# A change to a kernel

A Trainium2 kernel in Tile. Each change is traced through the code before it is run; then its result is given, and at the end why.

## The inputs

The reference program's inputs, by name, type and shape:

~~~text
L0_attn_x: float32 [4, 2048, 512]
L0_attn_ln_g: float32 [512]
L0_attn_ln_b: float32 [512]
L0_attn_W_qkv: float32 [512, 1536]
L0_attn_b_qkv: float32 [1536]
L0_attn_W_gate: float32 [512, 512]
L0_attn_b_gate: float32 [512]
L0_attn_W_proj: float32 [512, 512]
L0_attn_b_proj: float32 [512]
L0_ffn_U1: float32 [512, 128]
L0_ffn_V1: float32 [128, 2048]
L0_ffn_b1: float32 [2048]
L0_ffn_U2: float32 [2048, 128]
L0_ffn_V2: float32 [128, 512]
L0_ffn_b2: float32 [512]
~~~

## The kernel

This version passes the check below.

~~~python
from contextlib import ExitStack
import concourse.bass as bass
import concourse.tile as tile
from concourse import mybir
from concourse._compat import with_exitstack
from concourse.masks import make_identity, make_upper_triangular
F32 = mybir.dt.float32
I32 = mybir.dt.int32
AF = mybir.ActivationFunctionType
ALU = mybir.AluOpType
AX = mybir.AxisListType
P = 128
EPS = 1e-5
@with_exitstack
def tile_linear_attention_block(
    ctx: ExitStack,
    tc: tile.TileContext,
    x: bass.AP,
    ln_g: bass.AP,
    ln_b: bass.AP,
    w_qkv: bass.AP,
    b_qkv: bass.AP,
    w_gate: bass.AP,
    b_gate: bass.AP,
    w_proj: bass.AP,
    b_proj: bass.AP,
    u1: bass.AP,
    v1: bass.AP,
    b1: bass.AP,
    u2: bass.AP,
    v2: bass.AP,
    b2: bass.AP,
    out: bass.AP,
):
    nc = tc.nc
    B, T, D = x.shape
    DH = 32
    H = D // DH
    NK = D // P
    HG = P // DH
    FF = v1.shape[1]
    NF = FF // P
    R = u1.shape[1]
    NJ = 4
    NP = 2
    BT = NP * P
    NC = B * T // P
    SEQ = T // P
    assert D == 512 and R == P and T % (NJ * P) == 0
    xf = x.flatten_outer_dims()
    of = out.flatten_outer_dims()
    const = ctx.enter_context(tc.tile_pool(name="const", bufs=1))
    xp = ctx.enter_context(tc.tile_pool(name="xp", bufs=12))
    work = ctx.enter_context(tc.tile_pool(name="work", bufs=1))
    psum = ctx.enter_context(tc.tile_pool(name="psum", bufs=1, space=bass.MemoryType.PSUM))
    dram = ctx.enter_context(tc.tile_pool(name="dram", bufs=1, space=bass.MemoryType.DRAM))
    def bank(name):
        return psum.tile([P, 512], F32, tag="bank", bufs=6, name=name)
    x_of = {}
    def load_x(c):
        t = xp.tile([P, D], F32, tag="x", name=f"x_{c}")
        nc.sync.dma_start(t, xf[bass.ts(c, P), :])
        x_of[c] = t
    def columns(src, n, name, queue):
        t = const.tile([P, n], F32, tag=name, name=name)
        queue.dma_start(t, src.rearrange("(k p) -> p k", p=P))
        return t
    def weights(src, name):
        k, n = src.shape[0] // P, src.shape[1]
        t = const.tile([P, k, n], F32, tag=name, name=name)
        step = max(1, k // 4)
        pieces = []
        for c in range(0, k, step):
            pieces.append(
                lambda c=c: nc.sync.dma_start(
                    t[:, c : c + step, :],
                    src[c * P : (c + step) * P, :].rearrange("(k p) n -> p k n", p=P),
                )
            )
        return t, pieces
    def load(pieces):
        for piece in pieces:
            piece()
    def row(src, tag, bufs, name, queue):
        t = work.tile([1, D], F32, tag=tag, bufs=bufs, name=name)
        queue.dma_start(t, src.unsqueeze(0))
        return t
    load_x(0)
    bg_one = row(b_gate, "a", 4, "bg_one", nc.scalar)
    bp_one = row(b_proj, "oT", 1, "bp_one", nc.scalar)
    b2_one = row(b2, "back", 1, "b2_one", nc.scalar)
    b_col = columns(ln_b, NK, "b_col", nc.scalar)
    g_col = columns(ln_g, NK, "g_col", nc.scalar)
    B11, B21, B22, T4, T1, T2, T3 = range(7)
    B12 = T3
    NH = NK // 2
    wgv = const.tile([P, 7, NH, D], F32, tag="wgv", name="wgv")
    wqk = const.tile([P, 7, NH, D], F32, tag="wqk", name="wqk")
    def load_half(t, slot, src, half, col):
        for k in range(NH):
            at = (half * NH + k) * P
            nc.sync.dma_start(t[:, slot, k, :], src[at : at + P, col : col + D])
    load_half(wgv, B11, w_gate, 0, 0)
    load_half(wgv, B21, w_gate, 1, 0)
    for c in range(1, NJ):
        load_x(c)
    load_half(wgv, B12, w_qkv, 0, 2 * D)
    load_half(wgv, B22, w_qkv, 1, 2 * D)
    load_half(wqk, B11, w_qkv, 0, 0)
    load_half(wqk, B21, w_qkv, 1, 0)
    bqkv_one = [row(b_qkv[bass.ts(n, D)], "a", 4, f"bqkv_one_{n}", nc.sync) for n in range(3)]
    load_half(wqk, B12, w_qkv, 0, D)
    load_half(wqk, B22, w_qkv, 1, D)
    for c in range(NJ, 2 * NJ):
        load_x(c)
    wp = const.tile([P, NK, D], F32, tag="wp", name="wp")
    for g in range(NK):
        halves = w_proj[bass.ts(g, P), :].rearrange("(two p) n -> two p n", two=2)
        for half in range(2):
            at = (half ^ (g % 2)) * (P // 2)
            nc.sync.dma_start(wp[at : at + P // 2, g, :], halves[half])
    b1_col = columns(b1, NF, "b1_col", nc.sync)
    u1_sb, pieces = weights(u1, "u1_sb")
    load(pieces)
    v1_sb, pieces = weights(v1, "v1_sb")
    load(pieces)
    u2_sb, pieces = weights(u2, "u2_sb")
    load(pieces)
    v2_sb, pieces = weights(v2, "v2_sb")
    load(pieces)
    def rows(t, slots):
        return [t[:, slot, k, :] for slot in slots for k in range(NH)]
    rows_of = [rows(wqk, (B11, B21)), rows(wqk, (B12, B22)), rows(wgv, (B12, B22))]
    rows_gate = rows(wgv, (B11, B21))
    ident = const.tile([P, P], F32, tag="ident", name="ident")
    make_identity(nc, ident)
    causal = const.tile([P, P], F32, tag="causal", name="causal")
    make_upper_triangular(nc, causal, val=1.0, diag=True)
    keep = const.tile([P, NK, P + 1], F32, tag="keep", name="keep")
    nc.gpsimd.memset(keep, 1.0)
    nc.gpsimd.memset(keep[:, :, 0:1], 0.0)
    eps_col = const.tile([P, 1], F32, tag="eps_col", name="eps_col")
    nc.gpsimd.memset(eps_col, EPS)
    first_root = const.tile([P, 1], F32, tag="first_root", name="first_root")
    nc.scalar.activation(first_root, eps_col, AF.Sqrt)
    def new_moments(name):
        return work.tile([P, NJ, nc.vector.BN_AGGR_DIM], F32, tag="mv", bufs=5, name=name)
    def moments(src, mv, j):
        st = work.tile([P, nc.vector.BN_STATS_DIM], F32, tag="st", bufs=3, name="st")
        nc.vector.bn_stats(st, src)
        nc.vector.bn_aggr(mv[:, j, :], st)
    def inverse_root(v, tag, name):
        n = v.shape[-1]
        sd = work.tile([P, 2 * NJ], F32, tag="sd", bufs=2, name=f"sd_{name}")[:, 0:n]
        nc.scalar.activation(sd, v, AF.Sqrt)
        rs = work.tile([P, 2 * NJ], F32, tag=tag, bufs=5, name=f"{tag}_{name}")[:, 0:n]
        nc.vector.reciprocal(rs, sd)
        return rs
    def inverse_root_by_steps(v, tag, name):
        n = v.shape[-1]
        rs = work.tile([P, 2 * NJ], F32, tag=tag, bufs=5, name=f"{tag}_{name}")[:, 0:n]
        nc.gpsimd.tensor_scalar(
            rs.bitcast(I32), v.bitcast(I32), -0.5, float(0x5F3759DF), ALU.mult, ALU.add
        )
        t = work.tile([P, 2 * NJ], F32, tag="newton_t", name=f"newton_t_{name}")[:, 0:n]
        for _ in range(3):
            nc.gpsimd.tensor_mul(t, rs, rs)
            nc.gpsimd.tensor_mul(t, t, v)
            nc.gpsimd.tensor_scalar(t, t, -0.5, 1.5, ALU.mult, ALU.add)
            nc.gpsimd.tensor_mul(rs, rs, t)
        return rs
    def variances(n, name):
        return work.tile([P, 2 * NJ], F32, tag="newton_v", bufs=2, name=f"v_{name}")[:, 0:n]
    def normalizer(mean, rs, name, engine):
        n = rs.shape[-1]
        shift = work.tile([P, NJ], F32, tag="shift", bufs=6, name=f"shift_{name}")[:, 0:n]
        engine.tensor_mul(shift, mean, rs)
        engine.tensor_scalar_mul(shift, shift, -1.0)
        return rs, shift
    def normalized(src, norm, j, name):
        t = work.tile([P, D], F32, tag="xn", bufs=2, name=name)
        rs, shift = norm
        nc.scalar.activation(
            t, src, AF.Identity, scale=rs[:, j : j + 1], bias=shift[:, j : j + 1]
        )
        return t
    def features_first(src, name):
        ps = bank(name)
        for k in range(NK):
            nc.tensor.transpose(ps[:, bass.ts(k, P)], src[:, bass.ts(k, P)], ident)
        return ps.rearrange("p (g t) -> p g t", t=P)
    NQ = P // DH
    def blocks(src, name):
        st = work.tile([P, NQ, NK, DH], F32, tag="blocks", bufs=3, name=f"blocks_{name}")
        nc.vector.transpose(
            st.rearrange("p j k t -> p k j t"), src.rearrange("p (k j m) -> p k j m", k=NK, m=DH)
        )
        return st
    back = []
    def transfers_back():
        while back:
            back.pop(0)()
    def turned_in_quarters(src, to, name):
        st = blocks(src, name)
        dr = dram.tile([P, NQ, P], F32, tag="dr", bufs=6, name=f"dr_{name}")
        nc.sync.dma_start(dr, st.rearrange("p j k t -> p j (k t)"))
        transfers_back()
        def read():
            for i in range(NQ):
                nc.sync.dma_start(
                    to[:, i].rearrange("p k t -> p (k t)"),
                    dr[i * DH : (i + 1) * DH].rearrange("m j f -> j m f"),
                )
        back.append(read)
    features = []
    def features_back():
        while features:
            features.pop(0)()
    def turned(src, new_tile, name):
        st = blocks(src, name)
        dr = dram.tile([DH, NQ, NK, NQ, DH], F32, tag="drn", bufs=2, name=f"drn_{name}")
        for i in range(NQ):
            nc.sync.dma_start(
                dr[:, :, :, i, :].rearrange("m j k t -> m (j k) t"),
                st[i * DH : (i + 1) * DH].rearrange("m j k t -> m (j k) t"),
            )
        features.append(
            lambda: nc.sync.dma_start(
                new_tile().rearrange("p k t -> p (k t)"),
                dr.rearrange("m j k i t -> j m (k i t)"),
            )
        )
    first_norm = {}
    def first_norm_factors(chunks, mv):
        n = len(chunks)
        at = slice(chunks[0] % NJ, chunks[-1] % NJ + 1)
        name = str(chunks[0])
        inverse, engine = inverse_root_by_steps, nc.gpsimd
        if chunks[0] < 2 * NJ:
            inverse, engine = inverse_root, nc.vector
        v = variances(2 * n, name)
        engine.tensor_scalar_add(v[:, 0:n], mv[:, at, 1], EPS)
        engine.tensor_scalar(v[:, n:], mv[:, at, 1], 1.0 + EPS, EPS * EPS, ALU.mult, ALU.add)
        rs = inverse(v, "rs_o", name)
        norm = normalizer(mv[:, at, 0], rs[:, n:], f"o{name}", engine)
        back = work.tile([P, NJ], F32, tag="unscale", bufs=2, name=f"unscale_{name}")[:, 0:n]
        engine.tensor_mul(back, rs[:, 0:n], rs[:, n:])
        engine.tensor_mul(back, back, v[:, n:])
        for n, c in enumerate(chunks):
            first_norm[c] = norm, n, back[:, n : n + 1]
    xlT_of = {}
    def normalize_chunk(c):
        norm, n, _ = first_norm[c]
        xl = normalized(x_of[c], norm, n, f"xl_{c}")
        def new_tile():
            if c not in xlT_of:
                xlT_of[c] = work.tile([P, NK, P], F32, tag="xlT", bufs=2, name=f"xlT_{c}")
            return xlT_of[c]
        if c >= NJ + 2:
            return lambda: turned(xl, new_tile, f"xl_{c}")
        return lambda: nc.scalar.copy(new_tile(), features_first(xl, f"ps_xl_{c}"))
    def project(c, w, name):
        ps = bank(name)
        for k in range(NK):
            nc.tensor.matmul(
                ps, xlT_of[c][:, k, :], w[k], start=(k == 0), stop=(k == NK - 1)
            )
        return ps
    def temp(name):
        return work.tile([P, D], F32, tag="tmp", bufs=5, name=name)
    def gate_of(c):
        ps = project(c, rows_gate, f"ps_g_{c}")
        gate = new_gate(c)
        gate_input(c, gate, ps)
        return gate
    def new_gate(c):
        return work.tile([P, D], F32, tag="gate", bufs=2, name=f"gate_{c}")
    def gate_input(c, gate, product):
        nc.vector.scalar_tensor_tensor(gate, product, first_norm[c][2], bg_row, ALU.mult, ALU.add)
    def sigmoid_of(c, gate):
        total = work.tile([P, 1], F32, tag="total", bufs=NJ, name=f"total_{c}")
        nc.scalar.activation(gate, gate, AF.Sigmoid, accum_out=total)
        rg = work.tile([P, 1], F32, tag="rg", bufs=NJ, name=f"rg_{c}")
        return total, rg
    def gate_factor(total, rg):
        nc.vector.tensor_scalar(rg, total, 1.0 / D, EPS, ALU.mult, ALU.add)
        nc.vector.reciprocal(rg, rg)
    def combinations(c):
        a, b = xlT_of[c], xlT_of[c + 1]
        s = work.tile([P, 4, NH, P], F32, tag="combos", name=f"combos_{c}")
        lo, hi = slice(0, NH), slice(NH, NK)
        nc.gpsimd.tensor_add(s[:, 0], b[:, lo], b[:, hi])
        nc.gpsimd.tensor_sub(s[:, 1], s[:, 0], a[:, lo])
        nc.gpsimd.tensor_sub(s[:, 2], a[:, lo], b[:, lo])
        nc.gpsimd.tensor_sub(s[:, 3], a[:, hi], s[:, 1])
        return s
    def half_product(ps, stationary, w, slot, more=False):
        for k in range(NH):
            nc.tensor.matmul(
                ps,
                stationary[:, k, :],
                w[:, slot, k, :],
                start=(k == 0 and not more),
                stop=(k == NH - 1),
                skip_group_check=True,
            )
    def gates_and_values(c, s, meanwhile):
        a, b = xlT_of[c], xlT_of[c + 1]
        lo, hi = slice(0, NH), slice(NH, NK)
        ps1 = bank(f"ps_g_{c}")
        half_product(ps1, a[:, lo], wgv, B11)
        t1 = temp(f"g1_{c}")
        nc.scalar.copy(t1, ps1)
        ps2 = bank(f"ps_gu_{c}")
        half_product(ps2, s[:, 1], wgv, T2)
        u2 = temp(f"gu2_{c}")
        nc.vector.tensor_add(u2, ps2, t1)
        ps5 = bank(f"ps_g_{c + 1}")
        half_product(ps5, s[:, 2], wgv, T3)
        u3 = temp(f"gu3_{c}")
        nc.vector.tensor_add(u3, ps5, u2)
        meanwhile()
        half_product(ps1, a[:, hi], wgv, B21, more=True)
        g0 = new_gate(c)
        gate_input(c, g0, ps1)
        done = [sigmoid_of(c, g0)]
        half_product(ps5, b[:, hi], wgv, T4, more=True)
        g1 = new_gate(c + 1)
        nc.vector.tensor_add(g1, ps5, u2)
        gate_input(c + 1, g1, g1)
        done.append(sigmoid_of(c + 1, g1))
        loaded = work.tile([P, 1], F32, tag="loaded", name=f"loaded_{c}")
        nc.scalar.activation(loaded, eps_col, AF.Gelu_apprx_tanh)
        ps3 = bank(f"ps_gt_{c}")
        half_product(ps3, s[:, 0], wgv, T1)
        t5 = temp(f"g5_{c}")
        nc.vector.tensor_add(t5, ps3, bqkv_row[:, 2 * D : 3 * D])
        ps4 = bank(f"ps_v_{c}")
        half_product(ps4, s[:, 3], wgv, B22)
        v0, v1 = new_values(c), new_values(c + 1)
        nc.vector.tensor_add(v0, ps4, t5)
        nc.gpsimd.tensor_add(v1, u3, t5)
        nc.gpsimd.tensor_add(v0, v0, u2)
        for n, g in enumerate((g0, g1)):
            gate_factor(*done[n])
            gates[c + n] = g, done[n][1]
        values[c], values[c + 1] = v0, v1
    def queries_and_keys(c, s, first=None, factors=None, queries=None, later=None):
        a, b = xlT_of[c], xlT_of[c + 1]
        bq, bkq = bqkv_row[:, 0:D], bqkv_row[:, D : 2 * D]
        def half(ps, stationary, slot, more=False):
            half_product(ps, stationary, wqk, slot, more)
        def square(c, n, t):
            gate, rg = gates[c]
            nc.vector.scalar_tensor_tensor(t, t, 0.0, gate, ALU.max, ALU.mult)
            if n == 0:
                nc.scalar.activation(t, t, AF.Square, scale=rg)
                nc.scalar.activation(t, t, AF.Identity, bias=eps_col)
                return t
            sq = work.tile([P, D], F32, tag="k", bufs=3, name=f"k_{c}")
            nc.scalar.activation(sq, t, AF.Square, scale=rg)
            return sq
        ps1 = bank(f"ps_q_{c}")
        half(ps1, a[:, 0:NH], B11)
        t1 = temp(f"t1_{c}")
        nc.vector.tensor_add(t1, ps1, bq)
        if first:
            first()
        ps2 = bank(f"ps_u2_{c}")
        half(ps2, s[:, 1], T2)
        u2 = temp(f"u2_{c}")
        nc.vector.tensor_add(u2, ps2, t1)
        half(ps1, a[:, NH:NK], B21, more=True)
        if factors:
            factors()
        nc.vector.tensor_add(t1, ps1, bq)
        q0 = square(c, 0, t1)
        if queries:
            queries()
        ps3 = bank(f"ps_t5_{c}")
        half(ps3, s[:, 0], T1)
        t5 = temp(f"t5_{c}")
        nc.vector.tensor_add(t5, ps3, bkq)
        u4 = temp(f"u4_{c}")
        nc.gpsimd.tensor_add(u4, u2, t5)
        qT0 = turn_queries(c, q0)
        ps5 = bank(f"ps_q_{c + 1}")
        half(ps5, s[:, 2], T3)
        u3 = temp(f"u3_{c}")
        nc.vector.tensor_add(u3, ps5, u2)
        if later:
            later()
        ps4 = bank(f"ps_k_{c}")
        half(ps4, s[:, 3], B22)
        nc.vector.tensor_add(u4, ps4, u4)
        k0 = square(c, 1, u4)
        nc.gpsimd.tensor_add(u3, u3, t5)
        half(ps5, b[:, NH:NK], T4, more=True)
        kq0 = turn_keys(c, k0)
        nc.vector.tensor_add(u2, ps5, u2)
        q1 = square(c + 1, 0, u2)
        k1 = square(c + 1, 1, u3)
        transfers_back()
        def second():
            qT1 = turn_queries(c + 1, q1)
            kq1 = turn_keys(c + 1, k1)
            pairs[c + 1] = k1, qT1, kq1
        pairs[c] = k0, qT0, kq0
        return second
    def values_of(c):
        ps = project(c, rows_of[2], f"ps_v_{c}")
        values[c] = v = new_values(c)
        nc.vector.tensor_add(v, ps, bqkv_row[:, 2 * D : 3 * D])
    def new_values(c):
        return work.tile([P, D], F32, tag="v", bufs=3, name=f"v_{c}")
    state = {"S": None, "sums": None, "bank": None}
    def turn_queries(c, q):
        qT = work.tile([P, NQ, NK, DH], F32, tag="qT", bufs=3, name=f"qT_{c}")
        turned_in_quarters(q, qT, f"q_{c}")
        return qT
    def turn_keys(c, k):
        t = work.tile([P, NQ, NK, DH], F32, tag="kq", bufs=2, name=f"kq_{c}")
        turned_in_quarters(k, t, f"k_{c}")
        nc.gpsimd.tensor_scalar_add(k, k, EPS)
        return t
    def new_keys(c):
        kT = work.tile([P, NK, P + 1], F32, tag="kT", bufs=2, name=f"kT_{c}")
        if c % SEQ == 0:
            nc.gpsimd.memset(kT[:, :, 0:1], 0.0)
        else:
            nc.gpsimd.tensor_copy(kT[:, :, 0:1], state["sums"][:, :, P : P + 1])
        return kT
    def keys_of(kT, kq):
        nc.scalar.activation(
            kT[:, :, 1 : P + 1].rearrange("p k (i t) -> p k i t", t=DH),
            kq.rearrange("p i k t -> p k i t"),
            AF.Identity,
            bias=eps_col,
        )
    def sums_of(c, kT, qT):
        sums = work.tile([P, NK, P + 1], F32, tag="sums", name=f"sums_{c}")
        flat = "p g t -> p (g t)"
        nc.vector.tensor_tensor_scan(
            sums.rearrange(flat),
            keep.rearrange(flat),
            kT.rearrange(flat),
            0.0,
            ALU.mult,
            ALU.add,
        )
        state["sums"] = sums
        qs = work.tile([P, NK, P], F32, tag="qsum", name=f"qsum_{c}")
        nc.gpsimd.tensor_mul(
            qs.rearrange("p k (i t) -> p k i t", t=DH),
            qT.rearrange("p i k t -> p k i t"),
            sums[:, :, 1 : P + 1].rearrange("p k (i t) -> p k i t", t=DH),
        )
        return qs
    def scores_of(c, qT, kT):
        ps = [bank(f"ps_a_{c}_{r}") for r in range(HG)]
        for g in range(NK):
            for r in range(HG):
                rows = slice(r * DH, (r + 1) * DH)
                nc.tensor.matmul(
                    ps[r][:, bass.ts(g, P)],
                    kT[rows, g, 1 : P + 1],
                    qT[rows, :, g, :],
                    start=True,
                    stop=True,
                )
        scores = []
        for r in range(HG):
            a = work.tile([P, NK, P], F32, tag="a", bufs=4, name=f"a_{c}_{r}")
            nc.vector.tensor_tensor(
                a,
                ps[r].rearrange("p (g t) -> p g t", t=P),
                causal.unsqueeze(1).to_broadcast([P, NK, P]),
                ALU.mult,
            )
            scores.append(a)
        return scores
    def inverse_denominators(c, qs):
        back = work.tile([P, NK, P], F32, tag="back", name=f"back_{c}")
        nc.vector.transpose(back.rearrange("p g t -> p (g t)"), qs.rearrange("p g t -> p (g t)"))
        den = work.tile([P, H], F32, tag="den", bufs=2, name=f"den_{c}")
        nc.vector.reduce_sum(den, back.rearrange("p g (r d) -> p (g r) d", d=DH), axis=AX.X)
        nc.vector.tensor_scalar_add(den, den, EPS)
        inverse = work.tile([P, H], F32, tag="inverse", bufs=2, name=f"inverse_{c}")
        one, other = (
            t.rearrange("p (two odd i) -> p two odd i", two=2, odd=2) for t in (den, inverse)
        )
        nc.vector.reciprocal(other[:, :, 0], one[:, :, 0])
        lo, hi = slice(0, P // 2), slice(P // 2, P)
        nc.vector.reciprocal(other[lo, :, 1], one[hi, :, 1])
        nc.vector.reciprocal(other[hi, :, 1], one[lo, :, 1])
        den = inverse
        inv = work.tile([P, NK, P], F32, tag="back", name=f"inv_{c}")
        nc.vector.transpose(
            inv.rearrange("p g t -> p (g t)"), den.unsqueeze(2).to_broadcast([P, H, DH])
        )
        return inv
    def numerators_over(c, num, inv):
        oT = work.tile([P, NK, P], F32, tag="oT", name=f"oT_{c}")
        for odd in range(2):
            by_parity = "p (two odd) t -> p two odd t"
            nc.vector.tensor_tensor(
                oT.rearrange(by_parity, odd=2)[:, :, odd],
                num[odd][:, 0 : 2 * P].rearrange("p (two t) -> p two t", t=P),
                inv.rearrange(by_parity, odd=2)[:, :, odd],
                ALU.mult,
            )
        return oT
    def weighted(c, scores, qT, k, v, inv):
        S = state["S"]
        first = c % SEQ == 0
        num = [bank(f"ps_n_{c}"), bank(f"ps_m_{c}")]
        def place(g, r):
            at = r ^ (g % 2 * 2)
            return num[g % 2][at * DH : (at + 1) * DH, bass.ts(g // 2, P)]
        if not first:
            for g in range(NK):
                for r in range(HG):
                    rows = slice(r * DH, (r + 1) * DH)
                    nc.tensor.matmul(
                        place(g, r),
                        S[rows, g, :],
                        qT[rows, :, g, :],
                        start=(g < 2),
                        stop=False,
                        skip_group_check=True,
                    )
        for g in range(NK):
            for r in range(HG):
                h = g * HG + r
                nc.tensor.matmul(
                    place(g, r),
                    v[:, h * DH : (h + 1) * DH],
                    scores[r][:, g, :],
                    start=first and g < 2,
                    stop=True,
                    skip_group_check=True,
                )
        if inv is None:
            return num
        oT = numerators_over(c, num, inv)
        if c % SEQ != SEQ - 1:
            if first:
                state["bank"] = psum.tile([P, 512], F32, tag="S", name=f"ps_S_{c}")
            for g in range(NK):
                for r in range(HG):
                    h = slice((g * HG + r) * DH, (g * HG + r + 1) * DH)
                    nc.tensor.matmul(
                        state["bank"][r * DH : (r + 1) * DH, bass.ts(g, DH)],
                        k[:, h],
                        v[:, h],
                        start=first and g == 0,
                        stop=True,
                        skip_group_check=True,
                    )
            new = work.tile([P, NK, DH], F32, tag="S", bufs=2, name=f"S_{c}")
            nc.vector.tensor_copy(
                new, state["bank"][:, 0 : NK * DH].rearrange("p (g e) -> p g e", e=DH)
            )
            state["S"] = new
        return oT
    def project_out(c, oT, mv):
        ps = bank(f"ps_p_{c}")
        for g in range(NK):
            nc.tensor.matmul(ps, oT[:, g, :], wp[:, g, :], start=(g == 0), stop=(g == NK - 1))
        xt = x_of[c]
        nc.vector.tensor_add(xt, ps, xt)
        moments(xt, mv, c % NJ)
    x2T_of = {}
    def second_norm(chunks, mv):
        at = slice(chunks[0] % NJ, chunks[-1] % NJ + 1)
        name = str(chunks[0])
        v = variances(len(chunks), f"f{name}")
        nc.gpsimd.tensor_scalar_add(v, mv[:, at, 1], EPS)
        rs = inverse_root_by_steps(v, "rs_f", name)
        norm = normalizer(mv[:, at, 0], rs, f"f{name}", nc.gpsimd)
        def normalize(n, c):
            b, j = divmod(c, NP)
            if b not in x2T_of:
                x2T_of[b] = work.tile([P, NP, NQ, NK, DH], F32, tag="x2T", name=f"x2T_{b}")
            xt = x_of[c]
            x2 = normalized(xt, norm, n, f"x2_{c}")
            nc.gpsimd.tensor_add(xt, xt, b2_row)
            to = x2T_of[b][:, j]
            if c < NC - 1:
                turned_in_quarters(x2, to, f"x2_{c}")
                return None
            return lambda: nc.scalar.copy(
                to.rearrange("p i k t -> p k i t"),
                features_first(x2, f"ps_x2_{c}").rearrange("p k (i t) -> p k i t", t=DH),
            )
        return [lambda n=n, c=c: normalize(n, c) for n, c in enumerate(chunks)]
    def feed_forward(b):
        x2T = x2T_of.pop(b)
        held = {"h": {}}
        def down():
            ps = bank(f"ps_P_{b}")[:, 0:BT]
            for k in range(NK):
                nc.tensor.matmul(
                    ps,
                    u1_sb[:, k, :],
                    x2T[:, :, :, k, :].rearrange("p j i t -> p (j i) t"),
                    start=(k == 0),
                    stop=(k == NK - 1),
                )
            if b < NC // NP - 1:
                held["p"] = work.tile([P, BT], F32, tag="pT", name=f"pT_{b}")
            else:
                held["p"] = temp(f"pT_{b}")[:, 0:BT]
            nc.vector.tensor_copy(held["p"], ps)
        def hidden(f):
            ps = bank(f"ps_h_{b}_{f}")[:, 0:BT]
            nc.tensor.matmul(ps, v1_sb[:, 0, bass.ts(f, P)], held["p"], start=True, stop=True)
            h = work.tile([P, BT], F32, tag="h", bufs=3, name=f"h_{b}_{f}")
            nc.scalar.activation(h, ps, AF.Gelu_apprx_tanh, bias=b1_col[:, f : f + 1])
            held["h"][f] = h
        def gather(f):
            nc.tensor.matmul(
                held["q"], u2_sb[:, f, :], held["h"].pop(f), start=(f == 0), stop=(f == NF - 1)
            )
        def both(f):
            if f < NF:
                hidden(f)
            if f == 2:
                held["q"] = psum.tile([P, 512], F32, tag="acc", name=f"ps_Q_{b}")[:, 0:BT]
            if f >= 2:
                gather(f - 2)
            if f == NF + 1:
                held["qs"] = work.tile([P, BT], F32, tag="pT", name=f"qs_{b}")
                nc.vector.tensor_copy(held["qs"], held["q"])
        def up(j):
            c = b * NP + j
            ps = bank(f"ps_u_{c}")
            nc.tensor.matmul(ps, held["qs"][:, bass.ts(j, P)], v2_sb[:, 0, :], start=True, stop=True)
            xt = x_of.pop(c)
            nc.vector.tensor_add(xt, ps, xt)
            nc.sync.dma_start(of[bass.ts(c, P), :], xt)
        return (
            [down]
            + [lambda f=f: both(f) for f in range(NF + 2)]
            + [lambda j=j: up(j) for j in range(NP)]
        )
    rest = []
    def pump(n):
        for _ in range(min(n, len(rest))):
            rest.pop(0)()
    ones = keep[:, 0, 1 : P + 1]
    bg_row = const.tile([P, D], F32, tag="bg_row", name="bg_row")
    bqkv_row = const.tile([P, 3 * D], F32, tag="bqkv_row", name="bqkv_row")
    bp_row = const.tile([P, D], F32, tag="bp_row", name="bp_row")
    b2_row = const.tile([P, D], F32, tag="b2_row", name="b2_row")
    def spread(to, one, name):
        ps = bank(name)
        nc.tensor.matmul(ps, ones[0:1, :], one, start=True, stop=True)
        return lambda: nc.scalar.copy(to, ps)
    offsets = {}
    def offset_terms(n):
        t = offsets[n] = temp(f"offset_{n}")
        nc.vector.tensor_scalar_mul(t, rows_of[n][0], b_col[:, 0:1])
        for k in range(1, NK):
            nc.vector.scalar_tensor_tensor(
                t, rows_of[n][k], b_col[:, k : k + 1], t, ALU.mult, ALU.add
            )
        nc.vector.tensor_add(t[0:1, :], t[0:1, :], bqkv_one[n])
    def gain_in_weights(n, engine):
        for k in range(NK):
            w, gain = rows_of[n][k], g_col[:, k : k + 1]
            if engine is nc.scalar:
                engine.activation(w, w, AF.Copy, scale=gain)
            else:
                engine.tensor_scalar_mul(w, w, gain)
    def offset_sum(n):
        cols = slice(n * D, (n + 1) * D)
        ps = bank(f"ps_b_{n}")
        nc.tensor.matmul(ps, ones, offsets.pop(n), start=True, stop=True)
        if n == 1:
            nc.vector.tensor_sub(bqkv_row[:, cols], ps, bqkv_row[:, 0:D])
        else:
            nc.scalar.copy(bqkv_row[:, cols], ps)
    ctx.enter_context(tc.manual_schedule())
    mv_first = mv_second = None
    gates, values = {}, {}
    pairs = {}
    keys = {}
    combos = {}
    waiting = []
    def combine(c):
        combos[c] = combinations(c)
    def first_moments(n):
        nonlocal mv_first
        if n >= NC:
            return
        if n % NJ == 0:
            mv_first = new_moments(f"mv_{n // NJ}")
        moments(x_of[n], mv_first, n % NJ)
        if n % NJ == NJ - 1:
            first_norm_factors(range(n + 1 - NJ, n + 1), mv_first)
    def new_keys_in_step(c):
        kT = new_keys(c)
        keys_of(kT, pairs[c][2])
        keys[c] = kT, None
    def sums_and_products(c):
        if c not in keys:
            new_keys_in_step(c)
        kT = keys[c][0]
        keys[c] = kT, sums_of(c, kT, pairs[c][1])
    def scores_in_step(e):
        return scores_of(e, pairs[e][1], keys[e][0])
    def denominators_in_step(e):
        nc.gpsimd.tensor_add(x_of[e], x_of[e], bp_row)
        return inverse_denominators(e, keys[e][1])
    def rest_of_attention(e, scores, inv):
        return weighted(e, scores, pairs[e][1], pairs[e][0], values.pop(e), inv)
    def project_in_step(e, oT):
        nonlocal mv_second
        if e % NJ == 0:
            mv_second = new_moments(f"mv2_{e // NJ}")
        project_out(e, oT, mv_second)
    def nothing():
        pass
    def normalize_pair(c):
        if c < NC:
            return [normalize_chunk(n) for n in (c, c + 1)]
        return []
    def difference(w, to, engine):
        one, other = {T1: (B12, B11), T2: (B22, T1), T3: (B22, B12), T4: (B21, T2)}[to]
        engine.tensor_sub(w[:, to], w[:, one], w[:, other])
    early = work.tile([P, NP, NQ, NK, DH], F32, tag="x2T", name="xlT_early")
    for j in range(NP):
        xlT_of[2 + j] = early[:, j].rearrange("p i k t -> p (i k t)").rearrange(
            "p (k t) -> p k t", t=P
        )
    def sigmoids(chunks, inputs):
        done = [sigmoid_of(c, gate) for c, gate in zip(chunks, inputs)]
        for c, gate, (total, rg) in zip(chunks, inputs, done):
            gates[c] = gate, rg
        def factors():
            for total, rg in done:
                gate_factor(total, rg)
        return factors
    mv = new_moments("mv_0")
    moments(x_of[0], mv, 0)
    first_norm_factors([0], mv)
    spread(bg_row, bg_one, "ps_bg")()
    spread(bp_row, bp_one, "ps_bp")()
    b2_spread = spread(b2_row, b2_one, "ps_b2")
    normalize_chunk(0)()
    for c in range(1, NJ):
        moments(x_of[c], mv, c)
    first_norm_factors(range(1, NJ), mv)
    turn_xl = normalize_chunk(1)
    offset_terms(2)
    g0 = gate_of(0)
    turn_xl()
    offset_terms(0)
    turn_xl = [normalize_chunk(c) for c in (2, 3)]
    g1 = gate_of(1)
    b2_spread()
    gain_in_weights(2, nc.scalar)
    for turn in turn_xl:
        turn()
    offset_sum(2)
    gain_in_weights(0, nc.scalar)
    combine(0)
    offset_terms(1)
    gain_in_weights(1, nc.vector)
    difference(wqk, T1, nc.vector)
    difference(wqk, T2, nc.vector)
    values_of(0)
    offset_sum(0)
    values_of(1)
    difference(wqk, T3, nc.gpsimd)
    difference(wqk, T4, nc.gpsimd)
    offset_sum(1)
    sigmoids((0, 1), (g0, g1))()
    def moments_meanwhile():
        first_moments(NJ)
        first_moments(NJ + 1)
    second = queries_and_keys(0, combos.pop(0), later=moments_meanwhile)
    combine(2)
    second()
    transfers_back()
    g2 = gate_of(2)
    first_moments(NJ + 2)
    first_moments(NJ + 3)
    turn_xl = normalize_pair(NJ)
    g3 = gate_of(3)
    kT = new_keys(0)
    keys_of(kT, pairs[0][2])
    keys[0] = kT, None
    factors = sigmoids((2, 3), (g2, g3))
    values_of(2)
    for n in (8, 9):
        load_x(n)
    held = {}
    def sums_of_first():
        sums_and_products(0)
    def scores_of_first():
        held["scores"] = scores_in_step(0)
    second = queries_and_keys(
        2,
        combos.pop(2),
        sums_of_first,
        factors,
        scores_of_first,
        lambda: new_keys_in_step(1),
    )
    inv = denominators_in_step(0)
    oT = rest_of_attention(0, held["scores"], inv)
    for turn in turn_xl:
        turn()
    sums_and_products(1)
    scores = scores_in_step(1)
    combine(NJ)
    new_keys_in_step(2)
    values_of(3)
    project_in_step(0, oT)
    inv = denominators_in_step(1)
    for to in (T1, T2, T4, T3):
        difference(wgv, to, nc.gpsimd)
    oT = rest_of_attention(1, scores, inv)
    sums_and_products(2)
    scores = scores_in_step(2)
    second()
    transfers_back()
    project_in_step(1, oT)
    inv = denominators_in_step(2)
    waiting += second_norm([0, 1], mv_second)
    oT = rest_of_attention(2, scores, inv)
    for c in range(NJ, NC, 2):
        e = c - 1
        for n in (c + 6, c + 7):
            if n < NC:
                load_x(n)
        held = {}
        def denominators():
            held["inv"] = denominators_in_step(e)
        later = c == NJ
        if later:
            gates_and_values(c, combos[c], lambda: new_keys_in_step(e))
            sums_and_products(e)
            while waiting:
                waiting.pop(0)()
            transfers_back()
            project_in_step(2, oT)
            turn_xl = normalize_pair(c + 2)
        else:
            gates_and_values(c, combos[c], denominators)
        scores = scores_in_step(e)
        def turn_features():
            for turn in turn_xl:
                turn()
        second = queries_and_keys(c, combos.pop(c), later=turn_features if later else None)
        rest += feed_forward((c - 4) // NP)
        pump(1)
        if later:
            denominators()
        oT = rest_of_attention(e, scores, held["inv"])
        features_back()
        second()
        for n in range(c + 4 if later else c + 6, c + 8):
            first_moments(n)
        pump(4)
        project_in_step(e, oT)
        transfers_back()
        pump(2)
        sums_and_products(c)
        waiting += second_norm([e - 1, e], mv_second)
        pump(2)
        scores = scores_in_step(c)
        inv = denominators_in_step(c)
        pump(4)
        while waiting:
            waiting.pop(0)()
        transfers_back()
        oT = rest_of_attention(c, scores, inv)
        if c + 2 < NC:
            combine(c + 2)
        pump(6)
        project_in_step(c, oT)
        if c + 2 < NC:
            pump(len(rest))
            sums_and_products(c + 1)
        for turn in normalize_pair(c + 4):
            turn()
    e = NC - 1
    new_keys_in_step(e)
    scores = scores_in_step(e)
    pump(len(rest))
    sums_and_products(e)
    num = rest_of_attention(e, scores, None)
    waiting += second_norm([e - 1], mv_second)
    rest += feed_forward(NC // NP - 2)
    pump(1)
    inv = denominators_in_step(e)
    pump(3)
    oT = numerators_over(e, num, inv)
    waiting.pop(0)()
    transfers_back()
    pump(2)
    project_in_step(e, oT)
    norm = second_norm([e], mv_second)
    pump(7)
    turn = norm[0]()
    pump(5)
    turn()
    pump(len(rest) - NP)
    last = feed_forward(NC // NP - 1)
    last.pop(0)()
    pump(len(rest))
    rest += last
    pump(len(rest))
_INS = [
    "L0_attn_x",
    "L0_attn_ln_g",
    "L0_attn_ln_b",
    "L0_attn_W_qkv",
    "L0_attn_b_qkv",
    "L0_attn_W_gate",
    "L0_attn_b_gate",
    "L0_attn_W_proj",
    "L0_attn_b_proj",
    "L0_ffn_U1",
    "L0_ffn_V1",
    "L0_ffn_b1",
    "L0_ffn_U2",
    "L0_ffn_V2",
    "L0_ffn_b2",
]
_OUTS = [((4, 2048, 512), "float32")]
def kernel(**inputs):
    import numpy as _np
    import concourse.bacc as _bacc
    import concourse.tile as _tile
    from concourse import mybir as _mybir
    from concourse.bass_utils import run_bass_kernel_spmd as _run
    nc = _bacc.Bacc("TRN2", target_bir_lowering=False, num_devices=1)
    arrays, args = {}, []
    for name in _INS:
        a = _np.ascontiguousarray(inputs[name])
        arrays[f"in_{name}_dram"] = a
        args.append(
            nc.dram_tensor(
                f"in_{name}_dram", a.shape, _mybir.dt.from_np(a.dtype), kind="ExternalInput"
            ).ap()
        )
    for i, (shape, dtype) in enumerate(_OUTS):
        dt = _mybir.dt.from_np(_np.dtype(dtype))
        args.append(nc.dram_tensor(f"out_{i}_dram", shape, dt, kind="ExternalOutput").ap())
    with _tile.TileContext(nc) as tc:
        tile_linear_attention_block(tc, *args)
    r = _run(nc, [arrays], core_ids=[0])
    got = tuple(r.results[0][f"out_{i}_dram"] for i in range(len(_OUTS)))
    return got[0]
~~~

## The check

Each version is built for the chip and then run in the instruction-level simulator with its race detector on. The run must end, and the outputs must be finite and agree with the reference within bounds. A version can fail by a data race, a semaphore race, a deadlock, NaN or inf, wrong values, a read of memory that it has not written, or a refusal by the build. The simulator fills memory that was never written with NaN and refuses most reads of bytes that still belong to an earlier tile. Tile gives a tile its slot at its first write; tiles of one tag take their slots in the order in which the code first writes them, while other ready work may be reordered; a deadlock over slots is found when the kernel is built.

## Change 1, to the kernel above

~~~diff
--- before.py
+++ after.py
@@ -50,7 +50,7 @@
     xf = x.flatten_outer_dims()
     of = out.flatten_outer_dims()
     const = ctx.enter_context(tc.tile_pool(name="const", bufs=1))
-    xp = ctx.enter_context(tc.tile_pool(name="xp", bufs=12))
+    xp = ctx.enter_context(tc.tile_pool(name="xp", bufs=10))
     work = ctx.enter_context(tc.tile_pool(name="work", bufs=1))
     psum = ctx.enter_context(tc.tile_pool(name="psum", bufs=1, space=bass.MemoryType.PSUM))
     dram = ctx.enter_context(tc.tile_pool(name="dram", bufs=1, space=bass.MemoryType.DRAM))
@@ -87,7 +87,7 @@
         return t
     load_x(0)
     bg_one = row(b_gate, "a", 4, "bg_one", nc.scalar)
-    bp_one = row(b_proj, "oT", 1, "bp_one", nc.scalar)
+    bp_one = row(b_proj, "oT", 2, "bp_one", nc.scalar)
     b2_one = row(b2, "back", 1, "b2_one", nc.scalar)
     b_col = columns(ln_b, NK, "b_col", nc.scalar)
     g_col = columns(ln_g, NK, "g_col", nc.scalar)
@@ -113,12 +113,15 @@
     load_half(wqk, B22, w_qkv, 1, D)
     for c in range(NJ, 2 * NJ):
         load_x(c)
-    wp = const.tile([P, NK, D], F32, tag="wp", name="wp")
+    wp = const.tile([P, 7, NH, D // 2], F32, tag="wp", name="wp")
     for g in range(NK):
         halves = w_proj[bass.ts(g, P), :].rearrange("(two p) n -> two p n", two=2)
         for half in range(2):
             at = (half ^ (g % 2)) * (P // 2)
-            nc.sync.dma_start(wp[at : at + P // 2, g, :], halves[half])
+            for col, slot in enumerate(((B11, B12), (B21, B22))[g // NH]):
+                nc.sync.dma_start(
+                    wp[at : at + P // 2, slot, g % NH, :], halves[half][:, bass.ts(col, D // 2)]
+                )
     b1_col = columns(b1, NF, "b1_col", nc.sync)
     u1_sb, pieces = weights(u1, "u1_sb")
     load(pieces)
@@ -178,7 +181,7 @@
         engine.tensor_scalar_mul(shift, shift, -1.0)
         return rs, shift
     def normalized(src, norm, j, name):
-        t = work.tile([P, D], F32, tag="xn", bufs=2, name=name)
+        t = temp(name)
         rs, shift = norm
         nc.scalar.activation(
             t, src, AF.Identity, scale=rs[:, j : j + 1], bias=shift[:, j : j + 1]
@@ -500,7 +503,7 @@
         )
         return inv
     def numerators_over(c, num, inv):
-        oT = work.tile([P, NK, P], F32, tag="oT", name=f"oT_{c}")
+        oT = work.tile([P, NK, P], F32, tag="oT", bufs=2, name=f"oT_{c}")
         for odd in range(2):
             by_parity = "p (two odd) t -> p two odd t"
             nc.vector.tensor_tensor(
@@ -565,11 +568,58 @@
         return oT
     def project_out(c, oT, mv):
         ps = bank(f"ps_p_{c}")
-        for g in range(NK):
-            nc.tensor.matmul(ps, oT[:, g, :], wp[:, g, :], start=(g == 0), stop=(g == NK - 1))
+        for col, slots in enumerate(((B11, B21), (B12, B22))):
+            for g in range(NK):
+                nc.tensor.matmul(
+                    ps[:, bass.ts(col, D // 2)],
+                    oT[:, g, :],
+                    wp[:, slots[g // NH], g % NH, :],
+                    start=(g == 0),
+                    stop=(g == NK - 1),
+                    skip_group_check=True,
+                )
         xt = x_of[c]
         nc.vector.tensor_add(xt, ps, xt)
         moments(xt, mv, c % NJ)
+    def output_combinations(early, late, name):
+        s = work.tile([P, 4, NH, P], F32, tag="combos", name=f"outs_{name}")
+        lo, hi = slice(0, NH), slice(NH, NK)
+        nc.gpsimd.tensor_add(s[:, 0], early[:, lo], early[:, hi])
+        nc.gpsimd.tensor_sub(s[:, 1], s[:, 0], late[:, lo])
+        nc.gpsimd.tensor_sub(s[:, 2], late[:, lo], early[:, lo])
+        nc.gpsimd.tensor_sub(s[:, 3], late[:, hi], s[:, 1])
+        return s
+    def project_two_out(c, early, late, s, mv):
+        lo, hi = slice(0, NH), slice(NH, NK)
+        left, right = slice(0, D // 2), slice(D // 2, D)
+        xe, xl = x_of[c], x_of[c + 1]
+        sums = temp(f"p_{c}")
+        u2, u3 = sums[:, left], sums[:, right]
+        t1 = temp(f"p1_{c}")[:, left]
+        def half_bank(name):
+            return bank(f"ps_{name}_{c}")[:, left]
+        ps5 = half_bank("pt")
+        half_product(ps5, s[:, 0], wp, T1)
+        nc.vector.tensor_add(xe[:, right], ps5, xe[:, right])
+        ps1 = half_bank("p")
+        half_product(ps1, late[:, lo], wp, B11)
+        nc.scalar.copy(t1, ps1)
+        ps6 = half_bank("pu")
+        half_product(ps6, s[:, 1], wp, T2)
+        nc.vector.tensor_add(u2, ps6, t1)
+        half_product(ps1, late[:, hi], wp, B21, more=True)
+        nc.vector.tensor_add(xl[:, left], ps1, xl[:, left])
+        ps7 = half_bank("pv")
+        half_product(ps7, s[:, 2], wp, T3)
+        nc.vector.tensor_add(u3, ps7, u2)
+        half_product(ps5, s[:, 3], wp, B22, more=True)
+        nc.vector.tensor_add(xl[:, right], xl[:, right], u2)
+        nc.vector.tensor_add(xl[:, right], ps5, xl[:, right])
+        half_product(ps7, early[:, hi], wp, T4, more=True)
+        moments(xl, mv, (c + 1) % NJ)
+        nc.vector.tensor_add(xe, xe, sums)
+        nc.vector.tensor_add(xe[:, left], ps7, xe[:, left])
+        moments(xe, mv, c % NJ)
     x2T_of = {}
     def second_norm(chunks, mv):
         at = slice(chunks[0] % NJ, chunks[-1] % NJ + 1)
@@ -586,7 +636,7 @@
             x2 = normalized(xt, norm, n, f"x2_{c}")
             nc.gpsimd.tensor_add(xt, xt, b2_row)
             to = x2T_of[b][:, j]
-            if c < NC - 1:
+            if c < NC - 2:
                 turned_in_quarters(x2, to, f"x2_{c}")
                 return None
             return lambda: nc.scalar.copy(
@@ -687,6 +737,7 @@
     pairs = {}
     keys = {}
     combos = {}
+    results = {}
     waiting = []
     def combine(c):
         combos[c] = combinations(c)
@@ -697,8 +748,8 @@
         if n % NJ == 0:
             mv_first = new_moments(f"mv_{n // NJ}")
         moments(x_of[n], mv_first, n % NJ)
-        if n % NJ == NJ - 1:
-            first_norm_factors(range(n + 1 - NJ, n + 1), mv_first)
+        if n == 2 * NJ - 1:
+            first_norm_factors(range(NJ, 2 * NJ), mv_first)
     def new_keys_in_step(c):
         kT = new_keys(c)
         keys_of(kT, pairs[c][2])
@@ -714,14 +765,21 @@
         nc.gpsimd.tensor_add(x_of[e], x_of[e], bp_row)
         return inverse_denominators(e, keys[e][1])
     def rest_of_attention(e, scores, inv):
-        return weighted(e, scores, pairs[e][1], pairs[e][0], values.pop(e), inv)
-    def project_in_step(e, oT):
+        results[e] = weighted(e, scores, pairs[e][1], pairs[e][0], values.pop(e), inv)
+    def project_in_step(e):
         nonlocal mv_second
         if e % NJ == 0:
             mv_second = new_moments(f"mv2_{e // NJ}")
-        project_out(e, oT, mv_second)
-    def nothing():
-        pass
+        project_out(e, results.pop(e), mv_second)
+    def combine_results(e):
+        combos["out"] = output_combinations(results[e - 1], results[e], e - 1)
+    def project_two_in_step(e):
+        nonlocal mv_second
+        if (e - 1) % NJ == 0:
+            mv_second = new_moments(f"mv2_{e // NJ}")
+        project_two_out(
+            e - 1, results.pop(e - 1), results.pop(e), combos.pop("out"), mv_second
+        )
     def normalize_pair(c):
         if c < NC:
             return [normalize_chunk(n) for n in (c, c + 1)]
@@ -794,12 +852,12 @@
     keys[0] = kT, None
     factors = sigmoids((2, 3), (g2, g3))
     values_of(2)
-    for n in (8, 9):
-        load_x(n)
     held = {}
     def sums_of_first():
         sums_and_products(0)
     def scores_of_first():
+        for turn in turn_xl:
+            turn()
         held["scores"] = scores_in_step(0)
     second = queries_and_keys(
         2,
@@ -810,30 +868,30 @@
         lambda: new_keys_in_step(1),
     )
     inv = denominators_in_step(0)
-    oT = rest_of_attention(0, held["scores"], inv)
-    for turn in turn_xl:
-        turn()
+    rest_of_attention(0, held["scores"], inv)
     sums_and_products(1)
     scores = scores_in_step(1)
     combine(NJ)
     new_keys_in_step(2)
+    inv = denominators_in_step(1)
     values_of(3)
-    project_in_step(0, oT)
-    inv = denominators_in_step(1)
+    project_in_step(0)
     for to in (T1, T2, T4, T3):
         difference(wgv, to, nc.gpsimd)
-    oT = rest_of_attention(1, scores, inv)
+    rest_of_attention(1, scores, inv)
     sums_and_products(2)
     scores = scores_in_step(2)
     second()
     transfers_back()
-    project_in_step(1, oT)
+    project_in_step(1)
+    for to in (T1, T2, T4, T3):
+        difference(wp, to, nc.gpsimd)
     inv = denominators_in_step(2)
     waiting += second_norm([0, 1], mv_second)
-    oT = rest_of_attention(2, scores, inv)
+    rest_of_attention(2, scores, inv)
     for c in range(NJ, NC, 2):
         e = c - 1
-        for n in (c + 6, c + 7):
+        for n in (c + 4, c + 5):
             if n < NC:
                 load_x(n)
         held = {}
@@ -846,7 +904,6 @@
             while waiting:
                 waiting.pop(0)()
             transfers_back()
-            project_in_step(2, oT)
             turn_xl = normalize_pair(c + 2)
         else:
             gates_and_values(c, combos[c], denominators)
@@ -854,22 +911,25 @@
         def turn_features():
             for turn in turn_xl:
                 turn()
-        second = queries_and_keys(c, combos.pop(c), later=turn_features if later else None)
+        second = queries_and_keys(c, combos.pop(c), queries=turn_features if later else None)
         rest += feed_forward((c - 4) // NP)
         pump(1)
         if later:
             denominators()
-        oT = rest_of_attention(e, scores, held["inv"])
+        rest_of_attention(e, scores, held["inv"])
+        combine_results(e)
         features_back()
         second()
-        for n in range(c + 4 if later else c + 6, c + 8):
+        for n in (c + 4, c + 5):
             first_moments(n)
         pump(4)
-        project_in_step(e, oT)
+        project_two_in_step(e)
         transfers_back()
         pump(2)
         sums_and_products(c)
         waiting += second_norm([e - 1, e], mv_second)
+        if c + 4 < NC:
+            first_norm_factors([c + 4, c + 5], mv_first)
         pump(2)
         scores = scores_in_step(c)
         inv = denominators_in_step(c)
@@ -877,11 +937,10 @@
         while waiting:
             waiting.pop(0)()
         transfers_back()
-        oT = rest_of_attention(c, scores, inv)
         if c + 2 < NC:
             combine(c + 2)
-        pump(6)
-        project_in_step(c, oT)
+        pump(len(rest) - NP)
+        rest_of_attention(c, scores, inv)
         if c + 2 < NC:
             pump(len(rest))
             sums_and_products(c + 1)
@@ -892,22 +951,21 @@
     scores = scores_in_step(e)
     pump(len(rest))
     sums_and_products(e)
-    num = rest_of_attention(e, scores, None)
-    waiting += second_norm([e - 1], mv_second)
+    rest_of_attention(e, scores, None)
     rest += feed_forward(NC // NP - 2)
     pump(1)
     inv = denominators_in_step(e)
     pump(3)
-    oT = numerators_over(e, num, inv)
-    waiting.pop(0)()
-    transfers_back()
+    results[e] = numerators_over(e, results[e], inv)
+    combine_results(e)
     pump(2)
-    project_in_step(e, oT)
-    norm = second_norm([e], mv_second)
-    pump(7)
-    turn = norm[0]()
-    pump(5)
-    turn()
+    project_two_in_step(e)
+    turn_x2 = second_norm([e - 1, e], mv_second)
+    pump(8)
+    turn_x2 = [turn() for turn in turn_x2]
+    pump(4)
+    for turn in turn_x2:
+        turn()
     pump(len(rest) - NP)
     last = feed_forward(NC // NP - 1)
     last.pop(0)()
~~~

### Trace

1. Hunks in order.
- `xp` bufs 12 to 10; loads move to `c + 4, c + 5`, and loads 8, 9 leave the prologue.
- Tag "oT" gets 2 slots (`bp_one`, `oT`).
- `wp` becomes [P, 7, NH, 256], loaded into slots B11, B12, B21, B22.
- `normalized` takes `temp` (tag "tmp", 5 slots) instead of "xn".
- `project_out` runs two column halves in one bank.
- New `output_combinations` (tag "combos", 1 slot) and `project_two_out` (4 banks, 2 temps).
- `normalize` uses PE transposes for the last two chunks.
- `first_norm_factors` runs per pair from chunk 8; results are held in `results`.
- The prologue, loop and tail are reordered; `difference(wp, ...)` is added.

2. SBUF in bytes per partition. Old `wp` 4·512·4 = 8192, new 7·2·256·4 = 14336: +6144. "oT" +2048, `xp` −4096, "xn" −4096. The net is 0.

3. `wp` layout. `g // NH` picks the row half, `col` the column half. g=0: B11, B12 at k=0; g=3: B21, B22 at k=1. The half swap `at` is kept per g. The combinations mix g=0 with g=2 and g=1 with g=3, which have equal parity, so the swap agrees on both sides. B12 = T3 = slot 6. `project_in_step(0)` and `(1)` read B12 before `difference(wp, T3)` overwrites it, and T1 (reads B12) comes first in `(T1, T2, T4, T3)`. `project_in_step(2, oT)` is removed, so B12 is not read afterwards.

4. `project_out` flags. col=1, g=0 has `start=True` in the same bank after col=0 has finished. The Trainium skill, PSUM — Partial Sum Buffer, states that this clears bits and not data; col=0 accumulates no more, and its 256 columns stay readable.

5. Algebra of `project_two_out`. Let e1, e2 be early halves, l1, l2 late halves. s0=e1+e2, s1=s0−l1, s2=l1−e1, s3=l2−s1; T1=B12−B11, T2=B22−T1, T3=B22−B12, T4=B21−T2.
- u2 = s1·T2 + l1·B11; u3 = s2·T3 + u2.
- xl left: l1·B11 + l2·B21, correct.
- xl right: u2 + s0·T1 + s3·B22. The e terms give T2+T1−B22 = 0; l1 gives −T2+B11+B22 = B12; l2 gives B22. Correct.
- xe right: s0·T1 + u3. e1: T1+T2−T3 = B12; e2: B22; l1: −T2+B11+T3 = 0. Correct.
- xe left: u2 + s2·T3 + e2·T4. e1: T2−T3 = B11; e2: B21; l1: 0. Correct.
Each `more=True` group has its own bank, with bits set by its first group, and the first partial of `ps5` is read before the second is added. Each VectorE add has at most one PSUM input.

6. `bp_row` and norms. `denominators_in_step` adds the bias to x(e−1) and x(e) before the pair is projected: at c=4, chunk 2 in the prologue and chunk 3 under `if later`. `mv_second` is renewed when `(e - 1) % NJ == 0`: e=5 gives a new tile for 4, 5; e=7 fills columns 2, 3 of it. First norms: chunks 4–7 in the prologue, 8, 9 at c=4, then `normalize_pair(8)` at the end of that trip, before `denominators` touches x8. Columns 0:2 or 2:4 are written by `first_moments` just before.

7. Can `xp` with 10 slots deadlock? Trip c=4 loads 8, 9 with 0–7 live: 10. The `up` steps of block 0 (21 steps; pumps 1+4+2+2+4, then all but 2, then the rest) free x0, x1 in that trip. Trip c=6 loads 10, 11 into them. Each trip frees two before the next loads two.

8. Tag "unscale", 2 slots. `back` for 4–7 is last read in `gates_and_values(6)`. `back`(8, 9) at c=4 takes the other slot; `back`(10, 11) at c=6 comes after that read. "shift" (6) and "rs_o" (5) see two allocations per trip, read within the trip.

9. Tag "combos", 1 slot. Trip c: `combos[c]` is read out in `queries_and_keys`, then `combine_results(e)` writes, `project_two_in_step` reads, `combine(c + 2)` writes. Strict alternation. `combine(c + 2)` needs `xlT` of c+2, read back by `features_back()` earlier in the trip. Tag "oT": when oT(c) is written, oT(c−2) and oT(c−1) have both been released by `project_two` earlier in the same trip.

10. Tag "tmp" in the prologue, 5 slots; which tiles are live when a new one is first written?
- Early part: xl_0 freed by its transposes; xl_1, offset_2, offset_0, xl_2, xl_3 give at most 5, with xl_1 already freed.
- `queries_and_keys(0)` holds q0 (t1), u2, t5, u4, u3; after `second()`, q1 (u2) is transposed into `blocks` and all are free.
- `turn_xl = normalize_pair(NJ)` writes xl_4, xl_5: 2 live.
- `queries_and_keys(2)`: t1_2, u2_2 make 4. `queries()` now runs the turns (c=4, 5 < NJ+2, PE transposes), freeing xl_4, xl_5. That is the moved read that closes the prologue.
- Then t5, u4, and u3 with t1 freed at `turn_queries`: four live. u2_2 (q1 of chunk 3) lives until `second()`; no temp is written in between.

11. Do the moved turns have their `xlT` slots? xlT_4, xlT_5 (2 slots) replace xlT_0, xlT_1, last read in `queries_and_keys(0)`; chunks 2, 3 sit in `early`. Banks: `ps1` is consumed, two transposes, then four score banks, within 6.

12. Trip c=4. `gates_and_values`: g1, gu2, gu3, g5, all released inside it (GpSimd adds last). `waiting` writes x2_0, x2_1, each transposed at once by `turned_in_quarters`. `normalize_pair(6)` writes xl_6, xl_7, held. `queries_and_keys(4)`: t1, u2 make 4; `queries=turn_features` frees both through `blocks`; t5 is the fifth or a freed slot, u4, u3 follow. With the old `later=` position u4 would have been a sixth live tile; the moved hook closes it. Slots of "blocks" (3) are released by DMAs to DRAM issued at once; "drn" (2) is read at `features_back()`.

13. Later trips. `second()` frees u2 before `project_two_out` takes `p` and `p1`. `normalize_pair(c + 4)` turns immediately. Banks in `project_two_out`: 4, with no long-held bank alongside; `hidden` banks are drained per step.

14. Tag "x2T", 1 slot. At c=4, x2T_0 replaces `early`, last read by `values_of(3)` and `combine(2)`. x2T_1 is written at `transfers_back()` after `down` of block 0 ran at `pump(1)`.

15. Tail. `num` holds 2 banks until `numerators_over`; oT_63 takes the slot that oT_62 does not hold. x2_62, x2_63 are 2 temps, both returning lambdas since c ≥ NC−2 = 62; x2T_31 is written after `down` of block 30. Pumps 1+3+2+8+4 = 18, then 1 more leaves the two `up`. `pT_31` takes a temp. "acc" and "pT" order is as before.

16. Weighing. No fault was followed to a failure. The riskiest new use is the "tmp" tag in `queries_and_keys`, closed by `for turn in turn_xl: turn()` in `scores_of_first` and by `queries=turn_features`. Slot deadlock is the residual risk. The forecast is a pass.

Verdict before the run: it passes the check (chance of passing: 80 in 100).

### Result

The version passed the check. It also gave the right result on a Trainium2 chip.

## Why change 1 passed

A near version deadlocked:

~~~text
DeadlockException: Deadlock detected!
Tile u3_4_1094 (needed by I-1095, InstTensorTensor from kernel.py::393) is waiting for a slot of tag 'tmp' of pool 'work' (bufs=5); all of that tag's slots are held by t5_4_1082, u2_4_1071, u4_4_1084, xl_6_1031, xl_7_1033.
If the tiles on a line above must be live at the same time, raise bufs= for their tag or give some of them another tag.
  line 1014, in kernel: with _tile.TileContext(nc) as tc:
~~~

From that version to this one:

~~~diff
--- before.py
+++ after.py
@@ -857,9 +857,7 @@
         sums_and_products(0)
     def scores_of_first():
-        held["scores"] = scores_in_step(0)
-    def features_and_keys():
         for turn in turn_xl:
             turn()
-        new_keys_in_step(1)
+        held["scores"] = scores_in_step(0)
     second = queries_and_keys(
         2,
@@ -868,5 +866,5 @@
         factors,
         scores_of_first,
-        features_and_keys,
+        lambda: new_keys_in_step(1),
     )
     inv = denominators_in_step(0)
@@ -914,5 +912,5 @@
             for turn in turn_xl:
                 turn()
-        second = queries_and_keys(c, combos.pop(c), later=turn_features if later else None)
+        second = queries_and_keys(c, combos.pop(c), queries=turn_features if later else None)
         rest += feed_forward((c - 4) // NP)
         pump(1)
~~~

The change makes `normalized` draw from `temp`, so the normalized chunks share tag "tmp" (`bufs=5`) with the working tiles of `queries_and_keys`. The rule comes from the check and the message: a tile gets its slot at its first write, and a tag deadlocks when every slot is held by a tile whose last reader cannot run until the waiting write has run.

At `c == NJ`, `normalize_pair(c + 2)` writes `xl_6` and `xl_7` and leaves their turns pending. In the near version the hook was `later=turn_features`, which runs after `nc.vector.tensor_add(u3, ps5, u2)`. By then `t1_4` had been released by `turn_queries`, but `u2_4`, `t5_4`, `u4_4`, `xl_6` and `xl_7` held all five slots. The two `xl` tiles are read only in `later()`, after `u3`, by `nc.vector.transpose` in `blocks`, on the same engine as the add that writes `u3`. These are exactly the five holders the message names for `u3_4`.

With `queries=turn_features`, both `xl` tiles go into `blocks` before `t5` is written, and the count stays within five: `t1`, `u2`, `t5`, `u4`, then `u3` after `turn_queries` has read `t1`. The prologue gets the same move: `for turn in turn_xl: turn()` in `scores_of_first` frees `xl_4` and `xl_5` before `t5_2`. That half was not run on its own, and it is not the fault the message reports: all five holders belong to trip `c == NJ`, so the near version had got past `queries_and_keys(2)`. The kernel before the change kept these tiles in their own tag "xn". The near version gave no program.

The trace in hindsight. The forecast was right. Steps 10 and 12 decided it: they counted live "tmp" tiles in `queries_and_keys` and named the two moved hooks as what frees `xl_4`, `xl_5` and `xl_6`, `xl_7` before a sixth tile is needed. Two details are false. Step 12 names `u4` as the tile left over under the old `later=` position; in the message `u4_4` holds a slot and `u3_4` waits. Step 8 gives "rs_o" two allocations per trip; it gets one, from `first_norm_factors`. The slot deadlock left open in step 16 is settled by the build. The near version's message names the same tag and trip as step 12, with `xl_6` and `xl_7` among the holders.

To carry over. When a tile moves into a tag shared with other temporaries, list the tiles of that tag live at each first write, including those whose reader is a deferred callback. Check that the callback runs before the count exceeds `bufs`.
